# A change to a kernel

A Trainium2 kernel in raw Bass. Each change is traced through the code before it is run; then its result is given, and at the end why.

## The inputs

From the reference program:

~~~python
kernel_name = 'mk_macaron_d1_jaxref_r8_6ba0c9'
~~~

The reference program's inputs, by name, type and shape:

~~~text
L0_attn_x: float32 [8, 512, 128]
L0_attn_w_qkv: float32 [384, 128]
L0_attn_w_out: float32 [128, 128]
L0_ffn_cn_w1: float32 [128, 128]
L0_ffn_cn_b1: float32 [128]
L0_ffn_cn_w2: float32 [128, 64]
L0_ffn_cn_b2: float32 [64]
L0_ffn_cn_w3: float32 [64, 32]
L0_ffn_cn_b3: float32 [32]
L0_ffn_cn_w4: float32 [32, 1]
L0_ffn_cn_b4: float32 [1]
L0_ffn_gc_w1: float32 [128, 64]
L0_ffn_gc_b1: float32 [64]
L0_ffn_gc_w2: float32 [64, 32]
L0_ffn_gc_b2: float32 [32]
L0_ffn_gc_w3: float32 [32, 1]
L0_ffn_gc_b3: float32 [1]
L0_ffn_adaptive_range: float32 [1]
~~~

## The kernel

This version passes the check below. Parts that the changes do not touch are left out, as marked.

~~~python
from contextlib import ExitStack
import concourse.bass as bass
from concourse import mybir
P = 128
F32 = mybir.dt.float32
BF16 = mybir.dt.bfloat16
ALU = mybir.AluOpType
ACT = mybir.ActivationFunctionType
AX_X = mybir.AxisListType.X
EPS = 1e-5
BASE_COUPLING = 0.1
GF_SHARE, TF_SHARE = 0.7, 0.3
CYCLES = 3
# ... lines 14 to 16 left out
def macaron_kernel(nc, x, w_qkv, w_out, cn, gc, adaptive_range, cos_t, sin_t, ident_t, out):
    B, S, D = x.shape
    H, DH = 16, D // 16
    T = S // P
    HP = H // 2
    HALF = H // 2
    PAIRS = HALF // 2
    G = B // 4
    HEAD_ROWS = TERMS * DH
    MAX_ROW = 2 * HEAD_ROWS
    ROWS = MAX_ROW + 6
    SCALE = float(DH) ** -0.5
    VC = 32
    (w1, b1, w2, b2, w3, b3, w4, b4), (g1, gb1, g2, gb2, g3, gb3) = cn, gc
    with ExitStack() as ctx:
        def sb(name, shape, dt=F32):
            return ctx.enter_context(nc.sbuf_tensor(name, shape, dt))
        def sem(name):
            return ctx.enter_context(nc.semaphore(name))
        ps = ctx.enter_context(nc.psum_tensor("ps", [P, 8, 512], F32))
        xs = sb("xs", [P, B, T, D])
        st = sb("st", [P, B, T, D])
# ... lines 39 to 55 left out
        big = sb("big", [P, 8, T * S])
        by_group = big[:].rearrange("p (g j) (b s) -> p g j b s", g=G, b=4)
        xT, h1 = by_group[:, :, 0], by_group[:, :, 1]
        tmp = big[:].rearrange("p (g j) (b t d) -> p g j b t d", g=G, b=4, t=T)[:, :, 2]
        h2, h3 = by_group[:, :, 3, 0:2], by_group[:, :, 3, 2]
        wnat = big[:, 7, 3 * S:3 * S + 4 * D].rearrange("p (a d) -> p a d", a=4)
        probs = big
        xn = st[:, 0:2]
# ... lines 64 to 69 stand in the diff
        rc, rd = sb("rc", [P, S]), sb("rd", [P, S])
        parts = sb("parts", [P, 2, 3, S], BF16)
        qst = sb("qst", [ROWS, 2, HP, S], BF16)
        kst = sb("kst", [ROWS, 2, HP, 2, S], BF16)
        orow = sb("orow", [3, S], BF16)
        vst = sb("vst", [P, 2, T, H, VC])
        nmax = sb("nmax", [P, 2, T, 2, PAIRS])
        nres = sb("nres", [P, T, 2, PAIRS])
        nparts = sb("nparts", [P, T, 2, 3, PAIRS], BF16)
        mrow = sb("mrow", [6 * PAIRS, S], BF16)
        rden = sb("rden", [P, T, H])
        S_ = {}
        for name in (
            "ident_in half_ready ln_var x_in0 x_in1 x_in2 x_in3 w_in w1_in cst_in wc_in st_out setup_dve setup_pool ones_dma ident_ready halves "
            "wT_ready wT_copied ln_stats ln_mv ln_rstd ln_out x_new first_q "
            "xn_ready xT_ready xnT_done q_ready q_done k_ready k_done v_ready v_done swapped rope_a rope_b "
            "rope_c part1 res1 part2 parts_ready fill0 fill1 st_ready st_used s_ready s_used "
            "exp_done pv_ready pv_used pv_step n1 nr1 n2 n3 maxT_ready maxT_done mrow_out0 mrow_out1 "
            "oT_ready oT_rden oT_used on_done onT_ready onT_done proj_ready proj_done kept0 kept1"
        ).split():
            S_[name] = sem(name)
        for g in range(G):
            for name in "T_ready T_copied L1_ready h1_done L2_ready h2_done L3_ready h3_done L4_ready th_done cs0 cs1 cs_ready mul_done upd_dve mul_pool upd_pool gh1_ready gh1_done gh2_ready gh2_done gth_ready gth_done s0_ready half_added".split():
                S_[name, g] = sem(f"{name}_{g}")
        def s(name, g=None):
            return S_[name] if g is None else S_[name, g]
        x_dram = x.rearrange("b (t p) d -> p b t d", p=P)
        out_dram = out.rearrange("b (t p) d -> p b t d", p=P)
        col = lambda v: v.rearrange("(p a) -> p a", a=1)
        def waits_for(eng, semaphore, count):
            if not isinstance(count, int) or count > 0:
                eng.wait_ge(semaphore, count)
        block = ctx.enter_context(nc.Block())
# ... lines 103 to 108 stand in the diff
            for i in (-1, 0, 1):
                iteration(i, i % 2, i, i)
            with eng.Fori(1, B // 2 - 1) as j:
# ... lines 112 to 117 stand in the diff
            return ps[:, (g + step) % 2, 0:4]
        def coupling(g, k, a):
            v = cs[:, g, a:a + 2, k]
            return v.rearrange("p u t -> p t u").unsqueeze(3).to_broadcast([P, k.stop - k.start, 2, 32])
        @block.sync
        def _(sp):
            def load_x(pair):
                sp.dma_start(xs[:, 2 * pair:2 * pair + 2], x_dram[:, 2 * pair:2 * pair + 2])\
                    .then_inc(s(f"x_in{pair}"), 16)
            load_x(0)
            sp.dma_start(ident[:], ident_t).then_inc(s("ident_in"), 16)
            sp.dma_start(w1s[:], w1).then_inc(s("w1_in"), 16)
            sp.dma_start(b1s[:], col(b1)).then_inc(s("w1_in"), 16)
            load_x(1)
            sp.wait_ge(s("setup_dve"), 1)
# ... lines 133 to 141 left out
            for dst, src in jobs:
                sp.dma_start(dst, src).then_inc(s("wc_in"), 16)
            load_x(2)
            load_x(3)
            sp.dma_start(wnat[:, 3], w_out).then_inc(s("w_in"), 16)
            for j in range(2):
                src = w_qkv[j * D:(j + 1) * D].rearrange("(f hp par d) c -> par f d hp c", f=2, par=2, d=DH)
                for par in range(2):
                    for f in range(2):
                        r = 64 * par + 32 * f
                        sp.dma_start(wnat[r:r + 32, j], src[par, f]).then_inc(s("w_in"), 16)
            sp.dma_start(wnat[:, 2], w_qkv[2 * D:3 * D]).then_inc(s("w_in"), 16)
            sp.dma_start(cosb[:], cos_t).then_inc(s("cst_in"), 16)
            sp.dma_start(sinb[:], sin_t).then_inc(s("cst_in"), 16)
            sp.wait_ge(s("setup_pool"), 1)
            for q in range(2):
                for par in range(2):
# ... lines 159 to 165 stand in the diff
                        if (Q_PARTS, K_PARTS)[k][t] == part:
# ... lines 167 to 205 stand in the diff
            sp.wait_ge(s("st_out"), 16 * B)
        @block.gpsimd
        def _(pool):
            nc.gpsimd.memset(minus_half[:], -0.5).then_inc(s("half_ready"), 1)
            def multiply(it, g):
                pool.wait_ge(s("cs_ready", g), it + 1)
                b, k = 4 * g + 3, slice(3 * T, 4 * T)
                for a in range(2):
                    last = nc.gpsimd.tensor_tensor(
# ... lines 215 to 218 left out
            def update(it, g):
                multiply(it, g)
                pool.wait_ge(s("mul_pool", g), it + 1)
                nc.gpsimd.tensor_tensor(st[:, 4 * g + 3], st[:, 4 * g + 3], tmp[:, g, 3], ALU.add)\
# ... lines 223 to 227 left out
            def cycles(n):
                with pool.Fori(0, CYCLES - 1) as c:
                    for g in range(G):
                        update(CYCLES * n + c, g)
            def rope_and_split(b, k):
                n = 2 * b + k - 1
                pool.wait_ge(s("q_done" if k == 0 else "k_done"), b + 1)
                nc.gpsimd.tensor_tensor(ra[:], qkf[:, k], cosb[:], ALU.mult).then_inc(s("rope_a"), 1)
                pool.wait_ge(s("swapped"), n + 2)
                nc.gpsimd.tensor_tensor(rb[:], qksw[:, k], sinb[:], ALU.mult).then_inc(s("rope_b"), 1)
# ... lines 238 to 245 stand in the diff
                nc.gpsimd.tensor_tensor(rd[:], rc[:], parts[:, k, 0], ALU.subtract).then_inc(s("res1"), 1)
                nc.gpsimd.tensor_tensor(parts[:, k, 1], rc[:], parts[:, k, 0], ALU.subtract).then_inc(s("part2"), 1)
                pool.wait_ge(s("res1"), n + 1)
                pool.wait_ge(s("part2"), n + 1)
                nc.gpsimd.tensor_tensor(parts[:, k, 2], rd[:], parts[:, k, 1], ALU.subtract)\
                    .then_inc(s("parts_ready"), 1)
            def iteration(i, q, first, last):
                if first >= 0 and last <= B - 3:
                    invert(LN_CALLS + i + 2, slice(q, q + 1))
                    rope_and_split(i + 2, 0)
                    rope_and_split(i + 2, 1)
            pool.wait_ge(s("half_ready"), 1)
            for pair in range(LN_CALLS):
                invert(pair, slice(2 * pair, 2 * pair + 2))
            nc.gpsimd.memset(orow[:], 1.0)
            nc.gpsimd.memset(kst[:].rearrange("p q h e c -> p (q h e c)").bitcast(F32), 0.0)\
                .then_inc(s("setup_pool"), 1)
            cycles(0)
# ... lines 264 to 269 stand in the diff
            rope_and_split(1, 0)
            rope_and_split(1, 1)
            pipeline(pool, iteration)
            for pair in range(LN_CALLS):
                invert(LN_CALLS + B + pair, slice(2 * pair, 2 * pair + 2))
            cycles(1)
            for g in range(G):
                multiply(2 * CYCLES - 1, g)
        @block.vector
        def _(dve):
# ... lines 280 to 283 left out
            nc.vector.memset(vst[:].rearrange("p q t h c -> p (q t h) c")[:, :, DH:DH + 1], 1.0)\
# ... lines 285 to 290 left out
            def token_variance(call, slots):
# ... lines 292 to 296 left out
                nc.vector.tensor_scalar(var[:, slots], mv[:, slots, :, 1], EPS, None, ALU.add)\
                    .then_inc(s("ln_var"), 1)
            def normalise_tokens(src, dst, slot, ready):
                for t in range(T):
                    last = nc.vector.tensor_scalar(dst[:, t], src[:, t], mv[:, slot, t, 0:1], rstd[:, slot, t:t + 1],
                                                   ALU.subtract, ALU.mult)
                last.then_inc(ready, 1)
            def pair_variance(n, pair):
                call, slots = (LN_CALLS + B) * n + pair, slice(2 * pair, 2 * pair + 2)
                if n == 0:
                    dve.wait_ge(s(f"x_in{pair}"), 16)
                token_stats(call, [xs[:, 2 * pair], xs[:, 2 * pair + 1]], slots)
                dve.wait_ge(s("ln_stats"), call + 1)
                token_variance(call, slots)
            def pair_normalise(n, pair):
                dve.wait_ge(s("ln_rstd"), (LN_CALLS + B) * n + pair + 1)
                for b in (2 * pair, 2 * pair + 1):
                    normalise_tokens(xs[:, b], st[:, b], b, s("ln_out"))
# ... lines 315 to 321 left out
            def couple(it, g):
                dve.wait_ge(s("th_done", g), it + 1)
                waits_for(dve, s("mul_pool", g), it)
                nc.vector.scalar_tensor_tensor(
                    cs[:, g, 0].rearrange("p (b t) -> p b t", b=4), th[:, g], ar_tf[:],
                    s0[:, 4 * g:4 * g + 4].unsqueeze(2).to_broadcast([P, 4, T]), ALU.mult, ALU.add)\
# ... lines 328 to 332 left out
            def multiply(g, k):
                for a in range(2):
                    last = nc.vector.tensor_tensor(
# ... lines 336 to 338 left out
                last.then_inc(s("mul_done", g), 1)
            def update(it, g):
# ... lines 341 to 343 left out
                for k in range(3):
                    dve.wait_ge(s("mul_done", g), 3 * it + k + 1)
                    nc.vector.tensor_tensor(st[:, 4 * g + k], st[:, 4 * g + k], tmp[:, g, k], ALU.add)\
                        .then_inc(s("upd_dve", g), 1)
            def add_half(v, b):
                x_b = xs[:, b].rearrange("p t d -> p (t d)")
                return nc.vector.scalar_tensor_tensor(x_b, v.rearrange("p t d -> p (t d)"), 0.5, x_b,
                                                      ALU.mult, ALU.add)
            def add_state(n, g):
                for k in range(4):
                    if k < 3:
                        dve.wait_ge(s("upd_dve", g), 3 * (CYCLES - 1) * (n + 1) - 2 + k)
                    else:
                        dve.wait_ge(s("upd_pool", g), (CYCLES - 1) * (n + 1))
                    add_half(st[:, 4 * g + k], 4 * g + k).then_inc(s("half_added", g), 1)
            def finish(n, g, k):
                if k < 3:
                    dve.wait_ge(s("mul_done", g), 3 * (CYCLES * (n + 1) - 1) + k + 1)
                else:
                    dve.wait_ge(s("mul_pool", g), CYCLES * (n + 1))
                dve.wait_ge(s("half_added", g), 4 * n + k + 1)
                add_half(tmp[:, g, k], 4 * g + k).then_inc(s("x_new"), 1)
            def cycles(n):
                for c in range(CYCLES - 1):
                    for g in range(G):
                        if c == 0:
                            dve.wait_ge(s("gth_done", g), n + 1)
                            nc.vector.tensor_scalar(s0[:, 4 * g:4 * g + 4], gth[:, 4 * g:4 * g + 4], ar_gf[:],
                                                    BASE_COUPLING, ALU.mult, ALU.add).then_inc(s("s0_ready", g), 1)
                            dve.wait_ge(s("s0_ready", g), n + 1)
# ... lines 374 to 382 stand in the diff
            def split_max(b, half):
                n = 2 * b + half
                dve.wait_ge(s("s_used"), 2 * (b * H + (half + 1) * HALF))
                waits_for(dve, s("maxT_ready"), n)
                m = nmax[:, half]
                nc.vector.tensor_copy(nparts[:, :, :, 0], m).then_inc(s("n1"), 1)
                dve.wait_ge(s("n1"), n + 1)
                nc.vector.tensor_tensor(nres[:], m, nparts[:, :, :, 0], ALU.subtract).then_inc(s("nr1"), 1)
                dve.wait_ge(s("nr1"), n + 1)
                nc.vector.tensor_copy(nparts[:, :, :, 1], nres[:]).then_inc(s("n2"), 1)
                dve.wait_ge(s("n2"), n + 1)
                nc.vector.tensor_tensor(nparts[:, :, :, 2], nres[:], nparts[:, :, :, 1], ALU.subtract)\
                    .then_inc(s("n3"), 1)
            def normalise(i, lt):
                n = (i - 1) * T + lt
                dve.wait_ge(s("oT_ready"), n + 1)
                o = ps[:, 7, :].rearrange("p (h c) -> p h c", c=VC)
                nc.vector.reciprocal(rden[:, lt, :], o[:, :, DH]).then_inc(s("oT_rden"), 1)
                dve.wait_ge(s("oT_rden"), n + 1)
                waits_for(dve, s("onT_ready"), i - 1)
                nc.vector.tensor_tensor(on[:, lt].rearrange("p (h d) -> p h d", d=DH), o[:, :, 0:DH],
                                        rden[:, lt].unsqueeze(2).to_broadcast([P, H, DH]), ALU.mult)\
                    .then_inc(s("oT_used"), 1)
            def residual(i):
                dve.wait_ge(s("proj_ready"), i)
                nc.vector.tensor_tensor(batch_of(xs, i - 1), ps[:, 7, :], batch_of(xs, i - 1), ALU.add)\
                    .then_inc(s("proj_done"), 1)
            def batch_of(v, b):
                if isinstance(b, int):
                    return v[:, b].rearrange("p t d -> p (t d)")
                return v[:].rearrange("p b t d -> p (b t d)")[:, bass.ds(b * (T * D), T * D)]
            def swap(b, k):
# ... lines 415 to 430 stand in the diff
                        dve.wait_ge(s("ln_rstd"), LN_CALLS + b + 1)
                        waits_for(dve, s("xT_ready"), b - 1)
# ... lines 433 to 450 stand in the diff
                dve.wait_ge(s("ln_stats"), LN_CALLS + b + 1)
                token_variance(LN_CALLS + b, slice(b, b + 1))
            def first_normalise(b):
                dve.wait_ge(s("ln_rstd"), LN_CALLS + b + 1)
                normalise_tokens(xs[:, b], xn[:, b], b, s("xn_ready"))
            def rope_and_split_first_q():
                fa, fb, fc, fd = (xT[:, 0, j] for j in range(4))
                dve.wait_ge(s("cst_in"), 32)
                dve.wait_ge(s("q_done"), 1)
                swap(0, 0)
                nc.vector.tensor_tensor(fa, qkf[:, 0], cosb[:], ALU.mult).then_inc(s("first_q"), 1)
                dve.wait_ge(s("k_done"), 1)
                swap(0, 1)
                dve.wait_ge(s("swapped"), 1)
# ... lines 465 to 476 stand in the diff
                pair_normalise(0, pair)
            halves()
            for pair in range(LN_CALLS // 2, LN_CALLS):
                pair_variance(0, pair)
            for pair in range(LN_CALLS // 2, LN_CALLS):
                pair_normalise(0, pair)
            nc.vector.tensor_copy(ident_bf[:], ident[:]).then_inc(s("ident_ready"), 1)
            dve.wait_ge(s("halves"), 1)
            cycles(0)
# ... lines 486 to 498 stand in the diff
            couple(CYCLES - 1, 1)
            for k in range(3):
                multiply(1, k)
            for k in range(4):
                finish(0, 1, k)
            for k in range(2):
                dve.wait_ge(s("qk"[k] + "_done"), 2)
# ... lines 506 to 516 stand in the diff
            dve.wait_ge(s("proj_done"), B)
            pair_variance(1, LN_CALLS - 1)
            pair_normalise(1, LN_CALLS - 1)
            cycles(1)
            for g in range(G):
                couple(2 * CYCLES - 1, g)
                for k in range(3):
                    multiply(g, k)
                for k in range(4):
                    finish(1, g, k)
        @block.scalar
        def _(act):
            def evacuate(dst, src):
                return nc.scalar.activation(dst, src, ACT.Copy)
            def turned(it, g, first=False):
                for k in range(4):
                    act.wait_ge(s("T_ready", g), 4 * it + k + 1)
                    nc.scalar.activation(xT[:, g, k], ps[:, 4 * g + k, :], ACT.Copy,
                                         accum_out=gm[:, 4 * g + k:4 * g + k + 1] if first else None)\
                        .then_inc(s("T_copied", g), 1)
            def gelu1(it, g, ks):
                for k in ks:
                    act.wait_ge(s("L1_ready", g), 4 * it + k + 1)
                    nc.scalar.activation(h1[:, g, k], ps[:, 4 * g + k, :], ACT.Gelu, bias=b1s[:])\
                        .then_inc(s("h1_done", g), 1)
            def gelu2(it, g, ks=(0, 1)):
                for k in ks:
                    act.wait_ge(s("L2_ready", g), 2 * it + k + 1)
                    nc.scalar.activation(h2[:, g, k], ps[:, 4 * g + k, :], ACT.Gelu, bias=b2s[:])\
                        .then_inc(s("h2_done", g), 1)
            def gelu3(it, g):
                act.wait_ge(s("L3_ready", g), it + 1)
                nc.scalar.activation(h3[:, g], ps[:, 4 * g + 2, :], ACT.Gelu, bias=b3s[:]).then_inc(s("h3_done", g), 1)
            def tanh(it, g):
                act.wait_ge(s("L4_ready", g), it + 1)
                nc.scalar.activation(th[:, g].rearrange("p b t -> p t b"),
                                     ps[:, 4 * g + 3, 0:4 * T].rearrange("p (t b) -> p t b", b=4),
# ... lines 554 to 566 left out
            def first_cycle(n):
                it = CYCLES * n
# ... lines 569 to 591 left out
            def feed_forward(n):
                first_cycle(n)
                with act.Fori(1, CYCLES) as c:
                    it = CYCLES * n + c
# ... lines 596 to 601 left out
                gelu3(CYCLES * n + CYCLES - 1, 1)
                tanh(CYCLES * n + CYCLES - 1, 1)
            def exps(i, u):
                for mt in range(T):
                    act.wait_ge(s("st_ready"), (i * H + u) * T + mt + 1)
                    if mt == 0 and u % 4 == 0:
                        waits_for(act, s("pv_ready"), 4 * i + u // 4 - 1)
                    nc.scalar.activation(probs[:, u % 8, S * mt:S * (mt + 1)], ps[:, mt % 2, :],
                                         ACT.Exp, scale=SCALE).then_inc(s("exp_done"), 1)
            def take_pv(i, q, u):
# ... lines 612 to 615 left out
                waits_for(act, s("oT_ready"), T * (b - (g == 0)))
                evacuate(output_T(g, (q if b is i else 1 - q)), ps[:, 6, :]).then_inc(s("pv_used"), 1)
            def iteration(i, q, first, last):
                for u in range(H):
                    if first >= 0 and last <= B - 1:
                        exps(i, u)
                    if first >= 0 and last <= B - 3:
                        b = i + 2
                        if u == 2:
                            act.wait_ge(s("xT_ready"), b + 1)
                            evacuate(xnT[:, q], ps[:, 7, :]).then_inc(s("xnT_done"), 1)
                        if u in (3, 4):
                            k = u - 3
                            act.wait_ge(s("qk"[k] + "_ready"), b + 1)
# ... lines 630 to 643 stand in the diff
                            take_pv(i, q, u + 1)
            def take_onT(i):
# ... lines 646 to 656 stand in the diff
            for b in range(2):
                act.wait_ge(s("xT_ready"), b + 1)
                evacuate(xnT[:, b], ps[:, 0, :]).then_inc(s("xnT_done"), 1)
                for k in range(2):
                    act.wait_ge(s("qk"[k] + "_ready"), b + 1)
                    if b == 1 and k == 0:
                        act.wait_ge(s("first_q"), 2)
                    if b == 1 and k == 1:
                        act.wait_ge(s("rope_b"), 1)
                    evacuate(qkf[:, k], ps[:, 1 - k, :]).then_inc(s("qk"[k] + "_done"), 1)
            pipeline(act, iteration)
            iteration(B - 1, 1, B - 1, B - 1)
# ... lines 669 to 671 left out
        def _(pe):
            def turn(it, n, g, k, first):
                if first:
                    pe.wait_ge(s("ln_out"), B * n + 4 * g + k + 1)
                elif k < 3:
# ... lines 677 to 679 left out
                for t in range(T):
                    last = nc.tensor.transpose(ps[:, 4 * g + k, P * t:P * t + P], st[:, 4 * g + k, t], ident[:])
                last.then_inc(s("T_ready", g), 1)
            def layer1(it, g, ks):
                for k in ks:
                    pe.wait_ge(s("T_copied", g), 4 * it + k + 1)
                    nc.tensor.matmul(ps[:, 4 * g + k, :], w1s[:], xT[:, g, k], start=True, stop=True)\
                        .then_inc(s("L1_ready", g), 1)
            def layer2(it, g, pairs=(0, 1)):
                for pr in pairs:
                    pe.wait_ge(s("h1_done", g), 4 * it + 2 * pr + 2)
                    for k in range(2):
                        last = nc.tensor.matmul(ps[64 * k:64 * k + 64, 4 * g + pr, :], w2s[:], h1[:, g, 2 * pr + k],
                                                start=True, stop=True)
                    last.then_inc(s("L2_ready", g), 1)
            def layer3(it, g):
                pe.wait_ge(s("h2_done", g), 2 * it + 2)
                for pr in range(2):
                    last = nc.tensor.matmul(ps[64 * pr:64 * pr + 64, 4 * g + 2, :], w3s[:], h2[:, g, pr],
                                            start=True, stop=True)
                last.then_inc(s("L3_ready", g), 1)
            def layer4(it, g):
                pe.wait_ge(s("h3_done", g), it + 1)
                for t in range(T):
                    last = nc.tensor.matmul(ps[:, 4 * g + 3, 4 * t:4 * t + 4], h3[:, g, P * t:P * t + P], w4s[:],
                                            start=True, stop=True)
                last.then_inc(s("L4_ready", g), 1)
            def global1(n, g):
                pe.wait_ge(s("T_copied", g), 4 * CYCLES * n + 4)
                if g == 0:
                    pe.wait_ge(s("h2_done", 0), 2 * CYCLES * n + 1)
# ... lines 711 to 722 left out
            def first_cycle(n):
                it = CYCLES * n
                def between(u):
                    if n == 1:
                        side_work(B, 0, u, B, B)
                for k in range(4):
                    turn(it, n, 0, k, True)
                if n == 0:
                    pe.wait_ge(s("w1_in"), 32)
                for k in range(4):
                    layer1(it, 0, (k,))
                    between(7 + k)
# ... lines 735 to 743 stand in the diff
                layer4(it, 0)
                pe.wait_ge(s("halves"), 1)
                global3(n, 0)
                for k in range(4):
                    turn(it, n, 1, k, True)
                layer1(it, 1, (0, 1))
# ... lines 750 to 752 left out
                layer2(it, 1)
                global3(n, 1)
            def feed_forward(n):
                first_cycle(n)
                with pe.Fori(1, CYCLES) as c:
                    it = CYCLES * n + c
                    for g in range(G):
# ... lines 760 to 767 left out
                        layer2(it, g)
                layer3(CYCLES * n + CYCLES - 1, 1)
                layer4(CYCLES * n + CYCLES - 1, 1)
            def scores_T(i, q, u, mt):
                n = (i * H + u) * T + mt
                if u % HALF == 0 and mt == 0:
                    pe.wait_ge(s(f"mrow_out{u // HALF}"), 16 * i + 16)
                waits_for(pe, s("exp_done"), n - 1)
# ... lines 776 to 787 stand in the diff
                g = u // 4 - 1
                b, qb = (i, q) if g >= 0 else (i - 1, 1 - q)
                g, mt = g % 4, u % 4
                if mt == 0:
                    pe.wait_ge(s("exp_done"), (4 * b + g + 1) * 4 * T)
                    waits_for(pe, s("pv_used"), 4 * b + g)
                    if g == 0:
                        pe.wait_ge(s("v_done"), b + 1)
                for j in range(4):
                    h = 4 * g + j
                    last = nc.tensor.matmul(ps[32 * j:32 * j + 32, 6, :], vst[:, qb, mt, h, :],
# ... lines 799 to 801 left out
            def project(b, w, ready, xq):
                nc.tensor.matmul(ps[:, 7, :], wT[:, w], xnT[:, xq], start=True, stop=True).then_inc(s(ready), 1)
            def turn_max(b, half):
                pe.wait_ge(s("n3"), 2 * b + half + 1)
                for t in range(T):
                    last = nc.tensor.transpose(ps[0:6 * PAIRS, 7, 0:S // 2].bitcast(BF16)[:, P * t:P * t + P],
                                               nparts[:, t].rearrange("p a k h -> p (a k h)"), ident_bf[:])
                last.then_inc(s("maxT_ready"), 1)
            def side_work(i, q, u, first, last_i):
                a_on = first >= 0 and last_i <= B - 3
                c_on = first >= 1
                if u == 2 and a_on:
                    b = i + 2
                    waits_for(pe, s("proj_done"), i - 1)
                    waits_for(pe, s("maxT_done"), 2 * (i + 1) - 1)
                    waits_for(pe, s("v_done"), i + 1)
                    waits_for(pe, s("k_done"), i + 2)
                    pe.wait_ge(s("xn_ready"), b + 1)
                    for t in range(T):
                        last = nc.tensor.transpose(ps[:, 7, P * t:P * t + P], xn[:, q, t], ident[:])
# ... lines 822 to 828 left out
                if u == 5 and first >= 0 and last_i <= B - 1:
                    waits_for(pe, s("k_done"), i + 3 if a_on else 0)
                    waits_for(pe, s("proj_done"), i - 1 if not a_on else 0)
                    turn_max(i, 1)
                if u == 6 and first >= -1 and last_i <= B - 2:
                    waits_for(pe, s("k_done"), i + 3 if a_on else 0)
                    waits_for(pe, s("maxT_done"), 2 * i + 2 if first >= 0 else 0)
                    for t in range(T):
                        last = nc.tensor.matmul(ps[:, 7, P * t:P * t + P], xnT[:, 1 - q, P * t:P * t + P], wT[:, 2],
                                                start=True, stop=True)
                    last.then_inc(s("v_ready"), 1)
                if c_on and 7 <= u < 7 + T:
                    lt = u - 7
                    if lt == 0:
                        pe.wait_ge(s("pv_used"), 4 * i)
                        waits_for(pe, s("proj_done"), i - 1)
                        waits_for(pe, s("v_done"), i + 2 if last_i <= B - 2 else 0)
                        waits_for(pe, s("maxT_done"), 2 * i + 2 if last_i <= B - 1 else 0)
                    waits_for(pe, s("oT_used"), T * (i - 1) + lt)
# ... lines 848 to 873 stand in the diff
                            scores_T(i, q, u, t)
                        if s_on:
                            scores(i, q, u, t)
                    if pv_on:
                        products(i, q, u)
                    for t in (2, 3):
                        if st_on:
                            scores_T(i, q, u, t)
                        if s_on:
                            scores(i, q, u, t)
                    side_work(i, q, u, first, last)
# ... lines 885 to 887 left out
            for j in range(4):
                last = nc.tensor.transpose(ps[:, 1, P * j:P * j + P], wnat[:, j], ident[:])
            last.then_inc(s("wT_ready"), 1)
            for b in range(2):
                pe.wait_ge(s("xn_ready"), b + 1)
                waits_for(pe, s("k_done"), b)
                for t in range(T):
                    last = nc.tensor.transpose(ps[:, 0, P * t:P * t + P], xn[:, b, t], ident[:])
# ... lines 896 to 899 left out
                waits_for(pe, s("q_done"), b)
                for k in range(2):
                    nc.tensor.matmul(ps[:, 1 - k, :], wT[:, k], xnT[:, b], start=True, stop=True)\
                        .then_inc(s("qk"[k] + "_ready"), 1)
            pe.wait_ge(s("th_done", 1), CYCLES)
# ... lines 905 to 907 left out
            pipeline(pe, iteration)
            iteration(B - 1, 1, B - 1, B - 1)
# ... lines 910 to 917 left out
def shape_constants(S, D, H):
    import numpy as np
    dh = D // H
    half = dh // 2
    inv_freq = (np.float32(1.0) / np.float32(10000.0) ** (np.arange(half, dtype=np.float32) / np.float32(half)))
    ang = np.arange(S, dtype=np.float32)[:, None] * inv_freq.astype(np.float32)[None, :]
    cos, sin = np.cos(ang).astype(np.float32).T, np.sin(ang).astype(np.float32).T
    cos = np.tile(np.repeat(np.concatenate([cos, cos]), H // 4, axis=0), (4, 1))
    sin = np.tile(np.repeat(np.concatenate([-sin, sin]), H // 4, axis=0), (4, 1))
    return (np.ascontiguousarray(cos), np.ascontiguousarray(sin), np.eye(128, dtype=np.float32))
def kernel(**inputs):
# ... lines 929 to 939 left out
    B, S, D = inputs['L0_attn_x'].shape
# ... lines 941 to 945 left out
~~~

## The check

Each version is built for the chip and then run in the instruction-level simulator with its race detector on. The run must end, and the outputs must be finite and agree with the reference within bounds. A version can fail by a data race, a semaphore race, a deadlock, NaN or inf, wrong values, a read of memory that it has not written, or a refusal by the build. The simulator fills memory that was never written with NaN and refuses most reads of bytes that still belong to an earlier tile.

## Change 1, to the kernel above

~~~diff
--- before.py
+++ after.py
@@ -64,6 +64,7 @@
         ra, rb = st[:, 2].rearrange("p t d -> p (t d)"), st[:, 3].rearrange("p t d -> p (t d)")
         oT = st[:, 4:8].rearrange("p g t d -> p g (t d)")
         oT0 = sb("oT0", [P, S])
+        first_parts = big[:, 1, :].bitcast(BF16).rearrange("p (k a s) -> p k a s", k=2, a=4)
         on, onT = sb("on", [P, T, D]), sb("onT", [P, S])
         xnT = sb("xnT", [P, 2, S])
         qkf, qksw = sb("qkf", [P, 2, S]), sb("qksw", [P, 2, S])
@@ -103,6 +104,7 @@
         WC_DMAS = 21
         SWAP_ROWS = PAIRS * DH // 2
         SWAPPED = [(r + SWAP_ROWS) % (2 * SWAP_ROWS) for r in range(2 * SWAP_ROWS)]
+        LEAD = H - 4
         LN_CALLS = B // 2
         FILL = 16 * 2 * 2 * TERMS
         def pipeline(eng, iteration):
@@ -112,6 +114,10 @@
                 for q in range(2):
                     iteration(2 * j + q, q, 2, B - 3)
             iteration(B - 2, (B - 2) % 2, B - 2, B - 2)
+        def ahead(i, q, u):
+            return (i, q, u + LEAD) if u < H - LEAD else (i + 1, 1 - q, u - (H - LEAD))
+        def maxima_on(first, last, u):
+            return (first >= 0 and last <= B - 1) if u < H - LEAD else (first >= -1 and last <= B - 2)
         def output_T(g, q):
             return oT0[:] if g == 0 and q else oT[:, g]
         def global_out(g, step):
@@ -159,7 +165,7 @@
                     r = MAX_ROW + 3 * par
                     sp.dma_start(kst[r:r + 3, q, :, par, :], orow[:].unsqueeze(1).to_broadcast([3, HP, S]))\
                         .then_inc(s("ones_dma"), 16)
-            def stack_part(q, half, k, part):
+            def stack_part(q, half, k, part, source=parts):
                 pairs = slice(PAIRS * half, PAIRS * (half + 1))
                 for par in range(2):
                     for t in range(TERMS):
@@ -167,39 +173,33 @@
                             r = HEAD_ROWS * par + t * DH
                             p0 = 64 * par + PAIRS * DH * half
                             dst = kst[r:r + DH, q, pairs, par, :] if k else qst[r:r + DH, q, pairs, :]
-                            sp.dma_start(dst, parts[p0:p0 + PAIRS * DH, k, part, :]).then_inc(s(f"fill{half}"), 16)
+                            sp.dma_start(dst, source[p0:p0 + PAIRS * DH, k, part, :]).then_inc(s(f"fill{half}"), 16)
             def fill(b, q, half):
                 if half == 0:
                     sp.wait_ge(s("parts_ready"), 2 * b + 1)
-                elif not isinstance(b, int) or b >= 2:
-                    sp.wait_ge(s("st_ready"), T * H * (b - 1))
+                if not isinstance(b, int) or b >= 2:
+                    stack_free(b, half)
                 for k in range(2):
                     for part in range(3):
                         stack_part(q, half, k, part)
-            def max_rows(b, q, half):
-                sp.wait_ge(s("maxT_done"), 2 * b + half + 1)
-                sp.dma_start(qst[MAX_ROW:ROWS, q, PAIRS * half:PAIRS * (half + 1), :], mrow[:])\
-                    .then_inc(s(f"mrow_out{half}"), 16)
+            def stack_free(b, half):
+                sp.wait_ge(s("st_ready"), T * (H * (b - 2) + HALF * (half + 1)))
             def iteration(i, q, first, last):
                 if first >= 0 and last <= B - 2:
                     fill(i + 1, 1 - q, 1)
-                if first >= 0:
-                    max_rows(i, q, 1)
-                if first >= 0 and last <= B - 2:
-                    max_rows(i + 1, 1 - q, 0)
                 if first >= 0 and last <= B - 3:
                     fill(i + 2, q, 0)
             for part, done in enumerate((4, 6, 7)):
                 sp.wait_ge(s("first_q"), done)
-                stack_part(0, 0, 0, part)
+                stack_part(0, 0, 0, part, first_parts)
             for part, done in enumerate(("part1", "part2", "parts_ready")):
                 sp.wait_ge(s(done), 1)
                 stack_part(0, 0, 1, part)
-            fill(0, 0, 1)
+            for k in (1, 0):
+                for part in range(3):
+                    stack_part(0, 1, k, part, parts if k else first_parts)
             fill(1, 1, 0)
-            max_rows(0, 0, 0)
             pipeline(sp, iteration)
-            iteration(B - 1, 1, B - 1, B - 1)
             for b in range(B):
                 sp.wait_ge(s("x_new"), B + b + 1)
                 sp.dma_start(out_dram[:, b], xs[:, b]).then_inc(s("st_out"), 16)
@@ -238,8 +238,9 @@
                 pool.wait_ge(s("rope_a"), n + 1)
                 pool.wait_ge(s("rope_b"), n + 1)
                 nc.gpsimd.tensor_tensor(rc[:], ra[:], rb[:], ALU.add).then_inc(s("rope_c"), 1)
-                for half in range(2):
-                    waits_for(pool, s(f"fill{half}"), FILL * b)
+                if not (k == 0 and isinstance(b, int) and b == 1):
+                    for half in range(2):
+                        waits_for(pool, s(f"fill{half}"), FILL * b)
                 nc.gpsimd.tensor_tensor(parts[:, k, 0], ra[:], rb[:], ALU.add).then_inc(s("part1"), 1)
                 pool.wait_ge(s("rope_c"), n + 1)
                 pool.wait_ge(s("part1"), n + 1)
@@ -264,6 +265,7 @@
             multiply(CYCLES - 1, 0)
             invert(LN_CALLS, slice(0, 1))
             pool.wait_ge(s("cst_in"), 32)
+            pool.wait_ge(s("mul_done", 0), 3 * CYCLES)
             rope_and_split(0, 1)
             invert(LN_CALLS + 1, slice(1, 2))
             multiply(CYCLES - 1, 1)
@@ -374,9 +376,10 @@
                         update(CYCLES * n + c, g)
                         if c == CYCLES - 2:
                             add_state(n, g)
-            def row_max(i, u, c):
-                dve.wait_ge(s("s_ready"), 2 * ((i + 1) * H + u) + c + 1)
-                half, hl = u // HALF, u % HALF
+            def row_max(i, q, u, c):
+                b, _, h = ahead(i, q, u)
+                dve.wait_ge(s("s_ready"), 2 * (b * H + h) + c + 1)
+                half, hl = h // HALF, h % HALF
                 nc.vector.tensor_reduce(nmax[:, half, 2 * c:2 * c + 2, hl % 2, hl // 2:hl // 2 + 1],
                                         ps[:, 2 + 2 * c:4 + 2 * c, :], AX_X, ALU.max, negate=True)\
                     .then_inc(s("s_used"), 1)
@@ -415,16 +418,16 @@
                 nc.vector.stream_shuffle(qksw[:, k], qkf[:, k], SWAPPED).then_inc(s("swapped"), 1)
             def iteration(i, q, first, last):
                 a_on = first >= 0 and last <= B - 3
-                s_on = first >= -1 and last <= B - 2
                 b = i + 2
                 tokens = batch_of(xs, b).rearrange("p (t d) -> p t d", t=T) if a_on else None
                 for u in range(H):
+                    s_on = maxima_on(first, last, u)
                     if a_on and u == 0:
                         token_stats(LN_CALLS + b, [tokens], slice(q, q + 1))
                     if a_on and u == 1:
                         dve.wait_ge(s("ln_stats"), LN_CALLS + b + 1)
                     if s_on:
-                        row_max(i, u, 0)
+                        row_max(i, q, u, 0)
                     if a_on and u == 1:
                         token_variance(LN_CALLS + b, slice(q, q + 1))
                     if a_on and u == 2:
@@ -433,18 +436,26 @@
                         normalise_tokens(tokens, xn[:, q], q, s("xn_ready"))
                     if first >= 1 and 8 <= u < 8 + T:
                         normalise(i, u - 8)
+                    if u == H - LEAD and first >= 0 and last <= B - 1:
+                        split_max(i, 1)
+                    if u == H - LEAD + HALF and first >= -1 and last <= B - 2:
+                        split_max(i + 1, 0)
+                    if first >= 1 and u == 13:
+                        residual(i)
                     if a_on and u in (4, 5):
                         dve.wait_ge(s("qk"[u - 4] + "_done"), b + 1)
                     if s_on:
-                        row_max(i, u, 1)
+                        row_max(i, q, u, 1)
                     if a_on and u in (4, 5):
                         swap(b, u - 4)
-                    if u == 3 and first >= 0 and last <= B - 1:
-                        split_max(i, 1)
-                    if u == HALF + 1 and s_on:
-                        split_max(i + 1, 0)
-                    if first >= 1 and u == 14:
-                        residual(i)
+                    if first >= B - 1 and last <= B - 1 and u == H - LEAD + 1:
+                        next_tokens()
+            def next_tokens():
+                dve.wait_ge(s("proj_done"), B - 2)
+                for pair in range(LN_CALLS - 1):
+                    pair_variance(1, pair)
+                for pair in range(LN_CALLS // 2):
+                    pair_normalise(1, pair)
             def first_norm(b):
                 dve.wait_ge(s("x_new"), b + 1)
                 token_stats(LN_CALLS + b, [xs[:, b]], slice(b, b + 1))
@@ -465,12 +476,12 @@
                 nc.vector.tensor_tensor(fb, qksw[:, 0], sinb[:], ALU.mult).then_inc(s("first_q"), 1)
                 dve.wait_ge(s("first_q"), 2)
                 nc.vector.tensor_tensor(fc, fa, fb, ALU.add).then_inc(s("first_q"), 1)
-                nc.vector.tensor_tensor(parts[:, 0, 0], fa, fb, ALU.add).then_inc(s("first_q"), 1)
+                nc.vector.tensor_tensor(first_parts[:, 0, 0], fa, fb, ALU.add).then_inc(s("first_q"), 1)
                 dve.wait_ge(s("first_q"), 4)
-                nc.vector.tensor_tensor(fd, fc, parts[:, 0, 0], ALU.subtract).then_inc(s("first_q"), 1)
-                nc.vector.tensor_tensor(parts[:, 0, 1], fc, parts[:, 0, 0], ALU.subtract).then_inc(s("first_q"), 1)
+                nc.vector.tensor_tensor(fd, fc, first_parts[:, 0, 0], ALU.subtract).then_inc(s("first_q"), 1)
+                nc.vector.tensor_tensor(first_parts[:, 0, 1], fc, first_parts[:, 0, 0], ALU.subtract).then_inc(s("first_q"), 1)
                 dve.wait_ge(s("first_q"), 6)
-                nc.vector.tensor_tensor(parts[:, 0, 2], fd, parts[:, 0, 1], ALU.subtract).then_inc(s("first_q"), 1)
+                nc.vector.tensor_tensor(first_parts[:, 0, 2], fd, first_parts[:, 0, 1], ALU.subtract).then_inc(s("first_q"), 1)
             for pair in range(LN_CALLS // 2):
                 pair_variance(0, pair)
             for pair in range(LN_CALLS // 2):
@@ -486,13 +497,12 @@
             couple(CYCLES - 1, 0)
             multiply(0, 0)
             finish(0, 0, 0)
+            first_norm(0)
             multiply(0, 1)
-            first_norm(0)
-            finish(0, 0, 1)
+            first_normalise(0)
             multiply(0, 2)
-            first_normalise(0)
-            finish(0, 0, 2)
-            finish(0, 0, 3)
+            for k in range(1, 4):
+                finish(0, 0, k)
             rope_and_split_first_q()
             first_norm(1)
             first_normalise(1)
@@ -506,11 +516,6 @@
                 swap(1, k)
             dve.wait_ge(s("x_new"), B)
             pipeline(dve, iteration)
-            dve.wait_ge(s("proj_done"), B - 2)
-            for pair in range(LN_CALLS - 1):
-                pair_variance(1, pair)
-            for pair in range(LN_CALLS // 2):
-                pair_normalise(1, pair)
             iteration(B - 1, 1, B - 1, B - 1)
             iteration(B, 0, B, B)
             pair_normalise(1, LN_CALLS - 2)
@@ -630,14 +635,14 @@
                             waits_for(act, s("rope_b"), 2 * b - 2 + k)
                             evacuate(qkf[:, k], ps[:, 7, :]).then_inc(s("qk"[k] + "_done"), 1)
                     if u == 5 and first >= 0 and last <= B - 1:
-                        take_max(i, 1)
-                    if u == 11 and first >= -1 and last <= B - 2:
-                        take_max(i + 1, 0)
+                        take_max(i, q, 1)
+                    if u == 13 and first >= -1 and last <= B - 2:
+                        take_max(i + 1, 1 - q, 0)
                     if u == 6 and first >= -1 and last <= B - 2:
                         act.wait_ge(s("v_ready"), i + 2)
                         evacuate(vst[:, 1 - q, :, :, 0:DH].rearrange("p t h d -> p (t h) d"),
                                  ps[:, 7, :].rearrange("p (a d) -> p a d", d=DH)).then_inc(s("v_done"), 1)
-                    if u == 12 and first >= 1:
+                    if u == 11 and first >= 1:
                         take_onT(i)
                     if u % 4 == 3:
                         if (u > 3 and first >= 0 and last <= B - 1) or (u == 3 and first >= 1):
@@ -646,11 +651,14 @@
                 act.wait_ge(s("onT_ready"), i)
                 waits_for(act, s("proj_ready"), i - 1)
                 evacuate(onT[:], ps[:, 7, :]).then_inc(s("onT_done"), 1)
-            def take_max(b, half):
+            def take_max(b, q, half):
                 n = 2 * b + half
                 act.wait_ge(s("maxT_ready"), n + 1)
                 waits_for(act, s(f"mrow_out{1 - half}"), 16 * (b + half))
                 evacuate(mrow[:], ps[0:6 * PAIRS, 7, 0:S // 2].bitcast(BF16)).then_inc(s("maxT_done"), 1)
+                act.wait_ge(s("maxT_done"), n + 1)
+                act.dma_start(qst[MAX_ROW:ROWS, q, PAIRS * half:PAIRS * (half + 1), :], mrow[:])\
+                    .then_inc(s(f"mrow_out{half}"), 16)
             feed_forward(0)
             act.wait_ge(s("wT_ready"), 1)
             evacuate(wT[:].rearrange("p a c -> p (a c)"), ps[:, 1, :]).then_inc(s("wT_copied"), 1)
@@ -735,9 +743,9 @@
                 if n == 0:
                     pe.wait_ge(s("wc_in"), 16 * WC_DMAS)
                 layer2(it, 0, (0,))
+                between(11)
+                layer2(it, 0, (1,))
                 between(12)
-                layer2(it, 0, (1,))
-                between(13)
                 global1(n, 0)
                 layer3(it, 0)
                 global2(n, 0)
@@ -776,12 +784,13 @@
                 nc.tensor.matmul(ps[:, mt % 2, :], kst[:, q, u // 2, u % 2, P * mt:P * mt + P],
                                  qst[:, q, u // 2, :], start=True, stop=True).then_inc(s("st_ready"), 1)
             def scores(i, q, u, lt):
-                if u % HALF == 0 and lt == 0:
-                    pe.wait_ge(s(f"fill{u // HALF}"), FILL * (i + 2))
+                b, qb, h = ahead(i, q, u)
+                if h % HALF == 0 and lt == 0:
+                    pe.wait_ge(s(f"fill{h // HALF}"), FILL * (b + 1))
                 if lt % 2 == 0:
-                    waits_for(pe, s("s_used"), 2 * ((i + 1) * H + u) + lt // 2 - 1)
-                mm = nc.tensor.matmul(ps[:, 2 + lt, :], qst[0:MAX_ROW, 1 - q, u // 2, P * lt:P * lt + P],
-                                      kst[0:MAX_ROW, 1 - q, u // 2, u % 2, :], start=True, stop=True)
+                    waits_for(pe, s("s_used"), 2 * (b * H + h) + lt // 2 - 1)
+                mm = nc.tensor.matmul(ps[:, 2 + lt, :], qst[0:MAX_ROW, qb, h // 2, P * lt:P * lt + P],
+                                      kst[0:MAX_ROW, qb, h // 2, h % 2, :], start=True, stop=True)
                 if lt % 2 == 1:
                     mm.then_inc(s("s_ready"), 1)
             def products(i, q, u):
@@ -848,26 +857,25 @@
                     for g in range(4):
                         last = nc.tensor.transpose(ps[:, 7, P * g:P * g + P], output_T(g, 1 - q)[:, P * lt:P * lt + P], ident[:])
                     last.then_inc(s("oT_ready"), 1)
-                if u == 11 and first >= -1 and last_i <= B - 2:
-                    waits_for(pe, s("oT_used"), T * i if c_on else 0)
-                    pe.wait_ge(s("v_done"), i + 2)
-                    turn_max(i + 1, 0)
-                if c_on and u == 12:
+                if c_on and u == 11:
                     pe.wait_ge(s("oT_used"), T * i)
-                    waits_for(pe, s("maxT_done"), 2 * i + 3 if last_i <= B - 2 else 0)
                     for t in range(T):
                         last = nc.tensor.transpose(ps[:, 7, P * t:P * t + P], on[:, t], ident[:])
                     last.then_inc(s("onT_ready"), 1)
-                if c_on and u == 13:
+                if c_on and u == 12:
                     pe.wait_ge(s("onT_done"), i)
                     for t in range(T):
                         last = nc.tensor.matmul(ps[:, 7, P * t:P * t + P], onT[:, P * t:P * t + P], wT[:, 3],
                                                 start=True, stop=True)
                     last.then_inc(s("proj_ready"), 1)
+                if u == 13 and first >= -1 and last_i <= B - 2:
+                    waits_for(pe, s("proj_done"), i if c_on else 0)
+                    pe.wait_ge(s("v_done"), i + 2)
+                    turn_max(i + 1, 0)
             def iteration(i, q, first, last):
                 for u in range(H):
                     st_on = first >= 0 and last <= B - 1
-                    s_on = first >= -1 and last <= B - 2
+                    s_on = maxima_on(first, last, u)
                     pv_on = (u >= 4 and st_on) or (u < 4 and first >= 1)
                     for t in (0, 1):
                         if st_on:
~~~

### Trace

1. Hunks in order, with S=512, D=128, B=8, T=4, H=16, HALF=8, PAIRS=4.
 - `first_parts`: a bf16 alias of `big[:,1]`. `LEAD`=12, `ahead`, `maxima_on`.
 - Sync: batch 0's q parts come from `first_parts`; `stack_free` replaces the old st_ready wait; the `max_rows` DMAs leave.
 - Pool: the fill wait is skipped for (b=1,k=0); a new `mul_done` wait of 9.
 - Vector: `row_max` shifted, `split_max` at u=4 and 12, `residual` at 13, `next_tokens` inside iteration 7, first norm reordered.
 - Scalar: `take_max` issues the mrow DMA; onT at u=11, half 0 at u=13.
 - Tensor: `scores` shifted; onT at 11, projection at 12, `turn_max(i+1,0)` at 13; `between` renumbered.

2. Head coverage. In iteration -1, u=4..15 gives batch 0 heads 0..11; iteration 0, u=0..3 gives heads 12..15, then batch 1. Iteration 6 is on for u>=4 (last<=6), batch 7 heads 0..11; iteration 7 only for u<4, heads 12..15. Tensor and vector use the same predicate. The PSUM wait for n=16b+h is `2n + lt//2 - 1`: lt=0 needs 2n-1, the c=0 maximum of the previous head; lt=2 needs 2n, its c=1 maximum. At n=0 the values are -1 and 0, skipped.

3. Does `split_max` read complete maxima? At u=4 it waits s_used 2(16i+16), last met by u=3, c=1; at u=12 it waits 2(16(i+1)+8), last met by u=11. The `row_max` issued just before it at u=4 writes half 0 while it reads half 1; at u=12 the reverse. Nothing overlaps.

4. `first_parts` occupies bf16 blocks 0..2 of `big[:,1]`, which is `h1[:,0]` batch 0 and half of batch 1. Earlier use: `layer2` of the last cycle, group 0. The first-q arithmetic follows `couple(CYCLES-1, 0)`, which waits th_done, downstream of layers 2 to 4. Later use: `exps(0,1)` writes `probs[:,1]`, the same bytes. Could a half-1 DMA still be reading? That exp waits st_ready from iteration 0, and Tensor issued `scores` for batch 0 head 8 in iteration -1 behind fill1 >= FILL. FILL counts every half-1 DMA of batch 0, so the alias is released in time.

5. Skipped Pool wait. `rope_and_split(1,0)` writes `parts[:,0]`, which batch 0 no longer uses: vector writes `first_parts`, and every k=0 `stack_part` of batch 0 names it. k=1 still waits FILL on both halves. `fill(1,1,0)` needs parts_ready 3, hence that k=1 wait, so batch 1 increments cannot satisfy batch 0's fill count. As for rd, its rewrite after the previous split's last read also happens from (1,0) to (1,1), where the FILL*b wait does not cover (1,0) either. For the chip, the Trainium skill's GPSIMD page says cores proceed independently on their own 16 partitions, and both accesses touch identical partitions; what orders the rewrite for the check is Pool's waits on rope_a and rope_b n+1, passed before rd is written and raised by products issued after the previous split's last read.

6. New `mul_done` wait: 3 multiplies times 3 cycles is 9. `ra` is `st[:,2]`, and `first_normalise(0)` now precedes `multiply(0,2)`, so k_done no longer implies that read. The wait covers it. Does it block? `first_normalise(0)` needs `invert(LN_CALLS)`, issued on Pool before the wait. `xn[:,0]` is `st[:,0]`: `finish(0,0,0)` has already waited mul_done 7 and half_added 1. `first_norm(0)` needs x_new 1, given by that finish.

7. `stack_free`. `fill(2,0,0)` waits st_ready 4*8=32: transposed scores of heads 0..7, batch 0. The direct scores of batch 0 ended at u=3, earlier on Tensor. `fill(2,0,1)` in iteration 1 waits 64; `fill(7,1,1)` in iteration 6 waits 4*(80+16)=384. MATMULs complete in program order by the Trainium skill's TensorE page, so the earlier direct reads are finished. Pool in iteration i needs fill1 FILL*(i+2), issued by sync at the head of iteration i behind iteration i-1's scores: no cycle.

8. Mrow DMA on Scalar. It waits maxT_done n+1, so `mrow` has landed in SBUF. A later `mrow` overwrite waits the other half's count: 16(b+1) on mrow_out0 for half 1, 16b on mrow_out1 for half 0, each met only by the preceding DMA. Destination rows MAX_ROW:ROWS of slot q were last read by `scores_T` of batch b-2, whose st_ready Scalar consumed in `exps`. Slots agree: `take_max(i, q, 1)` and `take_max(i+1, 1-q, 0)`. A DMA issued from ACT is legal HWDGE.

9. Bank 7 over a middle iteration: xn (2), q and k (3,4), max (5), v (6), oT (7..10), onT (11), projection (12), max (13). u=11 waits oT_used T*i; u=12 onT_done i; u=13 proj_done i, with v_done i+2 serving i=-1 and 0. Next u=2 waits maxT_done 2i+1 in its own numbering.
 Iterations 6 and 7 skip u=2, and u=5 then waits only proj_done i-1. Could `turn_max(7,1)` overwrite bank 7 while Scalar evacuates `turn_max(7,0)`? `scores_T(7,..)` at u=0 waited mrow_out0 16*8, raised by a DMA issued after maxT_done for that evacuation. That orders it.

10. Deadlock at u=11..13. Vector `normalise(i,3)` at u=11 follows oT at Tensor u=10; Tensor u=11 needs it; Scalar u=11 takes onT after all its exps for u=11; Tensor u=12 projects; vector residual at u=13 precedes only the c=1 maximum, while Tensor's u=13 scores need u=12's maxima. Scalar u=13 then takes the maximum. Mrow_out1 for u=8 comes from Scalar u=5, fed by vector u=4 and Tensor u=5. All forward edges.

11. Tail. `next_tokens` runs at u=5 of iteration 7 after proj_done 6, which covers batches 0..5, as read. It writes `st[:,0:4]`; Pool's `invert` for these calls follows its last rope, so `ra`/`rb` are free, and oT in `st[:,4:8]` is untouched. Tensor's `between(11)` and `between(12)` sit where onT and projection sat before, so the side work keeps its positions; Scalar's partner lines there are left out.

12. No fault found. The riskiest new access is the `big[:,1]` alias read by half-1 DMAs, closed by fill1 at `if h % HALF == 0 and lt == 0`; next is bank 7 in iterations 6 and 7, closed by the mrow_out0 wait in `scores_T`. The forecast is that the version passes.

Verdict before the run: it passes the check (chance of passing: 84 in 100).

### Result

The version passed the check.

## Why change 1 passed

A near version failed with a data race:

~~~text
RaceCondition: Single-core race (core 0)
WRITE(st) without proper synchronization with prior op READ(st) which is DVE instruction #190, but this WRITE is only synchronized with DVE instructions through #189.
Prior Instruction I-1030 : DVE TensorTensor out=[dt.float32@big_set+5120:[[16384, 128], [128, 4], [1, 64]]] in=[dt.float32@st_set+1088:[[4096, 128], [128, 4], [1, 64]], dt.float32@cs_set+8:[[96, 128], [1, 4], [16, 2], [0, 32]]] op=AluOpType.mult 
[cut]
~~~

From that version to this one:

~~~diff
--- before.py
+++ after.py
@@ -266,4 +266,5 @@
             invert(LN_CALLS, slice(0, 1))
             pool.wait_ge(s("cst_in"), 32)
+            pool.wait_ge(s("mul_done", 0), 3 * CYCLES)
             rope_and_split(0, 1)
             invert(LN_CALLS + 1, slice(1, 2))
~~~

The most fragile place is `ra`, an alias of `st[:, 2]`. Pool's `rope_and_split(0, 1)` writes it behind `pool.wait_ge(s("q_done" if k == 0 else "k_done"), b + 1)`. Previously `first_normalise(0)` came after `multiply(0, 2)`, so the chain from `xn_ready` through `xT_ready`, `xnT_done` and `k_ready` to `k_done` also covered that multiply. Now `first_normalise(0)` comes first, and k_done 1 says nothing about `multiply(0, 2)`.

The added `pool.wait_ge(s("mul_done", 0), 3 * CYCLES)` restores the order: two cycles in `cycles(0)` give 6, and the three multiplies after them give 7, 8 and 9.

The near version lacks only that line. Its message names a read at `st_set+1088` (1024 + 64, inside `st[:, 2]`) with output at `big_set+5120` (4096 + 1024, `tmp[:, 0, 2]`). That is an instruction of `multiply(0, 2)`. The write is synchronized only through #189, one short of #190. The writer's own line is cut, but the only line that differs stands on Pool just before `rope_and_split(0, 1)`, whose `ra` product writes `st[:, 2]`.

The rule comes from the message and the code: a write needs a wait that covers the other engine's earlier read. The wait cannot block for ever, because `invert(LN_CALLS, slice(0, 1))`, which `first_normalise(0)` needs, is issued before it on Pool.

The trace in hindsight. The forecast was right. Step 6 decided it: it saw that "k_done no longer implies that read", recounted 9 correctly and checked that the new wait cannot block. Step 12 ranked the `big[:,1]` alias as the riskiest access, while the near version broke at the place step 6 had closed. The pass settles, for the checker, the alias release in step 4, the skipped fill wait in step 5 and the bank 7 order in step 9. Step 11 rested partly on left-out Scalar lines and said so; step 6 rested on `multiply`, whose body is partly left out, though the message shows its operands. Step 5's remark on two Pool instructions over the same partitions is settled for a chip by no run.

To carry over. When a producer is moved ahead of another instruction on its engine, list which earlier reads its semaphore chain used to cover for a buffer alias, and check that a wait still covers each one without depending on anything issued after it.
